# Two-layer cross-attention transformer with sine and block-quantised FP4 feed-forward stages

A Trainium2 kernel in raw Bass, and a series of changes to it. Each change is traced through the code, then its result is given.

The kernel keeps the 32 row tiles of `x` in SBUF and runs `attention`, `ffn_sine` and `ffn_fp4` as software pipelines, in which each engine's `step(i)` works on several neighbouring tiles at once. In `attention` the tensor engine makes queries, scores, transposes of `shifted`, the `psO` products with `vblk` and the `psY` projection, while the scalar engine takes exponentials and the vector and gpsimd engines do maxima, normalisation and residuals. Before the loop the context is turned into keys and into the block-masked values `vblk`, through PSUM banks that the loop uses again later. `ffn_fp4` first transposes weight groups through five rotating banks and splits the first `LOWS` of them into high and low parts. Named semaphores with running counts order the engines; inside one engine the code relies on issue order and on further waits.

## The inputs

The reference program's inputs, by name, type and shape:

~~~text
x: float32 [4, 1024, 256]
ctx_1024: float32 [4, 77, 256]
mask_BxSxS2_ik0: int32 [4, 1024, 77]
L0_xattn_Wq: float32 [256, 256]
L0_xattn_bq: float32 [256]
L0_xattn_Wk: float32 [256, 256]
L0_xattn_bk: float32 [256]
L0_xattn_Wv: float32 [256, 256]
L0_xattn_bv: float32 [256]
L0_xattn_Wo: float32 [256, 256]
L0_xattn_bo: float32 [256]
L0_ffn_W1: float32 [256, 1024]
L0_ffn_b1: float32 [1024]
L0_ffn_quantum_phases: float32 [1024]
L0_ffn_quantum_weights_real: float32 [1024]
L0_ffn_quantum_weights_imag: float32 [1024]
L0_ffn_W2: float32 [1024, 256]
L0_ffn_b2: float32 [256]
L1_xattn_W_kv: float32 [256, 512]
L1_xattn_b_kv: float32 [512]
L1_xattn_W_q: float32 [256, 256]
L1_xattn_b_q: float32 [256]
L1_xattn_W_o: float32 [256, 256]
L1_xattn_b_o: float32 [256]
L1_ffn_w_gate: float32 [704, 256]
L1_ffn_w_up: float32 [704, 256]
L1_ffn_w_down: float32 [256, 704]
~~~

## The kernel

This version passes the check below. Parts that the changes do not touch are left out, as marked.

~~~python
from contextlib import ExitStack
import concourse.bass as bass
from concourse import mybir
P = 128
ALU = mybir.AluOpType
ACT = mybir.ActivationFunctionType
AX = mybir.AxisListType
F32 = mybir.dt.float32
BF16 = mybir.dt.bfloat16
I32 = mybir.dt.int32
F32R = mybir.dt.float32r
B, S, D, KV = 4, 1024, 256, 77
H, HD = 16, 16
FF0, FF1 = 1024, 704
KC = D // P
R = S // P
T = B * R
HK = H * KV
NCH = -(-HK // P)
HKP = NCH * P
CH = [c * P // KV for c in range(NCH)]
NJ = 3
VW = HD + 1
QB = 16
V_SLOTS = [(c, h, max(CH[c], 8 * h), min(CH[c] + NJ, 8 * h + 8)) for c in range(NCH) for h in range(KC)
           if CH[c] < 8 * h + 8 and CH[c] + NJ > 8 * h]
DVE_KEYS = 5
NF1 = -(-FF1 // P)
SCORE_BANKS = [(0, 6), (6, 12), (12, 16)]
EXP_GROUPS = [(0, 4), (4, 8), (8, 10)]
MAGIC = 1.5 * 2.0 ** 23
TWO_PI = 6.283185307179586
PI_IN = 3.1415925
MASKED = -1e20
ATT_FIRST, ATT_LAST, ATT_LOOP_FROM, ATT_LOOP_TO = -3, T + 2, 5, T - 3
GU_COLS = 2 * NF1 * D
W4_COLS = GU_COLS + KC * NF1 * P
W4_PIECES = ATT_LOOP_TO - ATT_LOOP_FROM
PIECE = W4_COLS // W4_PIECES
PB = PIECE // QB
assert PB * QB * W4_PIECES == W4_COLS
C_BQ, C_BK, C_BV, C_B1, C_TH, C_WR, C_WI, C_END = 0, 4, 8, 12, 20, 28, 36, 44
def valid(t, n=T):
    return not isinstance(t, int) or 0 <= t < n
def wait(eng, sem, count):
    if not isinstance(count, int) or count > 0:
        eng.wait_ge(sem, count)
def run_steps(step, first, last, loop_from, before_loop=None):
    for i in range(first, last):
        if i == loop_from and before_loop:
            before_loop()
        step(i, i % 2)
def build(nc, x_in, ctx_in, mask_in, att0_in, att1_in, w1_in, w2_in, w4_in, cols_in, rows_in,
          blockmask_in, headmask_in, ident_in, out):
    with ExitStack() as ctx:
        def sb(name, shape, dt=F32):
            return ctx.enter_context(nc.sbuf_tensor(name, shape, dt))
        def sem(name):
            return ctx.enter_context(nc.semaphore(name))
# ... lines 60 to 79 left out
        def own(stack, name, shape, dt=F32):
            g[name] = stack.enter_context(nc.sbuf_tensor(name, shape, dt))
# ... lines 82 to 99 left out
class Context:
    def __init__(self, nc, sem, g, l, ctx, psK, psVT, psV):
# ... lines 102 to 106 left out
        self.kTs = ctx.enter_context(nc.sbuf_tensor(f"b{l}_kTs", [P, 2, KC, B * KV], F32R))
        self.vT = ctx.enter_context(nc.sbuf_tensor(f"b{l}_vT", [P, KC, B, 3 * KV], F32))
# ... lines 109 to 115 left out
    def value_products(self, pe):
        nc, l, ctxT, wat, cols = self.nc, self.l, self.g["ctxT"], self.g["wat"][self.l], self.g["cols"]
        for h in range(KC):
            for k in range(KC):
                mm = nc.tensor.matmul(self.psVT[h][:, 0:B * KV], wat[:, k, 3 * D + h * P:3 * D + (h + 1) * P],
                                      ctxT[:, k, :], start=(k == 0), stop=(k == KC - 1))
            mm.then_inc(self.vT_mm, 1)
        for k in range(KC):
            mm = nc.tensor.matmul(self.psV[1][:, 0:D],
                                  cols[:, C_BV + 2 * l + k:C_BV + 2 * l + k + 1].broadcast_to([P, P]),
                                  wat[:, k, 2 * D:3 * D], start=(k == 0), stop=(k == KC - 1))
        mm.then_inc(self.bias_mm, 1)
    def value_transposes(self, pe):
        pe.wait_ge(self.vT_ready, KC)
        for n, (c, h, _, _) in enumerate(V_SLOTS):
            if n == 1:
                pe.wait_ge(self.bias_done, 1)
            if n >= 2:
                pe.wait_ge(self.vblk_done, n - 1)
            off = (c * P) % KV
            for b in range(B):
                mm = self.nc.tensor.transpose(self.psV[n % 2][:, b * P:(b + 1) * P], self.vT[:, h, b, off:off + P],
                                              self.g["ident"][:])
            mm.then_inc(self.v_mm, 1)
    def key_copies(self, act):
        bk = C_BK + 2 * self.l
        for h in range(KC):
            act.wait_ge(self.k_mm, h + 1)
            self.nc.scalar.activation(self.kTs[:, 0, h, :], self.psK[h][:, 0:B * KV], ACT.Identity,
                                      bias=self.g["cols"][:, bk + h:bk + h + 1]).then_inc(self.k_high, 1)
    def value_copies(self, act):
        for h in range(KC):
            act.wait_ge(self.vT_mm, h + 1)
            self.nc.scalar.copy(self.vT[:, h].rearrange("p b (r k) -> p b r k", r=3),
                                self.psVT[h][:, 0:B * KV].rearrange("p (b k) -> p b k", b=B).unsqueeze(2)
                                .broadcast_to([P, B, 3, KV])).then_inc(self.vT_ready, 1)
    def projection_high(self, act):
        self.nc.scalar.copy(self.g[f"wo{self.l}"][:, 0], self.g["wat"][self.l][:, :, 2 * D:3 * D]).then_inc(self.wo_high, 1)
    def head_block(self, b, n):
        return (self.g[f"kblk{self.l}"][:, :, b, :, n * KV:(n + 1) * KV],
# ... lines 156 to 161 left out
    def first_keys_on_vector(self, dve):
        dve.wait_ge(self.k_low, KC)
        for n in range(DVE_KEYS):
            dst, src, mask = self.head_block(0, n)
            self.nc.vector.tensor_scalar(dst, src, mask, None, ALU.mult).then_inc(self.first_keys, 1)
    def later_keys(self, act, n):
        dst, src, mask = self.head_block(1 + n // 8, n % 8)
        self.nc.scalar.activation(dst, src, ACT.Copy, scale=mask).then_inc(self.more_keys, 1)
# ... lines 170 to 182 left out
    def projection_low(self, dve):
        l, g = self.l, self.g
        dve.wait_ge(self.wo_high, 1)
        self.nc.vector.tensor_tensor(g[f"wo{l}"][:, 1], g["wat"][l][:, :, 2 * D:3 * D], g[f"wo{l}"][:, 0].bitcast(F32),
                                     ALU.subtract)
    def values(self, dve):
        nc, l, g = self.nc, self.l, self.g
        vb = g["vblk"][:].rearrange("p b (n w) -> p b n w", w=VW)
        if l == 0:
            nc.vector.tensor_copy(vb[:, :, :, HD:VW],
                                  g["blockmask"][:, :].unsqueeze(1).unsqueeze(3).broadcast_to([P, B, NCH * NJ, 1]))
        for n, (c, h, h0, h1) in enumerate(V_SLOTS):
            dve.wait_ge(self.v_mm, n + 1)
            i0, width, col = c * NJ + h0 - CH[c], h1 - h0, (h0 - 8 * h) * HD
            nc.vector.tensor_tensor(
                vb[:, :, i0:i0 + width, 0:HD],
                self.psV[n % 2][:].rearrange("p (b n) -> p b n", b=B)[:, :, col:col + width * HD]
                .rearrange("p b (n w) -> p b n w", w=HD),
                g["blockmask"][:, i0:i0 + width].unsqueeze(1).unsqueeze(3).broadcast_to([P, B, width, HD]),
                ALU.mult).then_inc(self.vblk_done, 1)
class Inputs:
    def __init__(self, nc, sem, g, ctx):
        self.nc, self.g = nc, g
        self.in_cols, self.in_const, self.in_ctx, self.in_wk, self.in_w0, self.ang_link, self.ang_ready, self.sin_ready = (
            sem(n) for n in ("in_cols", "in_const", "in_ctx", "in_wk", "in_w0", "ang_link", "ang_ready", "sin_ready"))
        self.expo_set = sem("expo_set")
        self.ang = ctx.enter_context(nc.sbuf_tensor("ang", [P, 4, 16], F32))
        self.linked = 0
# ... lines 211 to 241 left out
    def sines(self, act):
        act.wait_ge(self.ang_ready, 1)
        self.nc.scalar.activation(self.ang[:, 3, :], self.ang[:, 2, :], ACT.Sin).then_inc(self.sin_ready, 1)
# ... lines 245 to 264 left out
    def coefficients(self, dve):
        nc, ang, cols, thb = self.nc, self.ang, self.g["cols"], self.g["thb"]
        sn, cs = ang[:, 0, 0:8], ang[:, 0, 8:16]
        dve.wait_ge(self.sin_ready, 1)
        self.link(dve, nc.vector.tensor_tensor(cs, ang[:, 3, 8:16], cols[:, C_WR:C_WR + 8], ALU.mult))
        self.link(dve, nc.vector.tensor_tensor(sn, ang[:, 3, 0:8], cols[:, C_WI:C_WI + 8], ALU.mult))
        self.link(dve, nc.vector.tensor_tensor(sn, sn, cs, ALU.add))
        self.link(dve, nc.vector.scalar_tensor_tensor(self.g["coef"][:], sn, 0.1, cols[:, C_WI:C_WI + 8], ALU.mult,
                                                      ALU.mult))
        self.link(dve, nc.vector.tensor_scalar(thb[:], thb[:], 1.0 / TWO_PI, None, ALU.mult))
def w_high_parts(nc, act, g, n):
    src, high, _ = w_quarter(g, n)
    act.wait_ge(g["in_ffn"], 32)
    nc.scalar.copy(high, src).then_inc(g["w_high"], 1)
def w_low_parts(nc, dve, g, n):
    src, high, low = w_quarter(g, n)
    dve.wait_ge(g["w_high"], n + 1)
    nc.vector.tensor_tensor(low, src, high.bitcast(F32), ALU.subtract).then_inc(g["w_split"], 1)
# ... lines 283 to 287 left out
def w4_piece(g, n):
    return g["w4"][:, bass.ds(n * PIECE, PIECE)]
def by_block(ap):
    return ap.rearrange("p (b q) -> p b q", q=QB)
def w4_scales(nc, dve, g, n, u, part):
    sc, inv, neg = (g["w4scale"][:, u, e, :] for e in range(3))
    if part == 0:
        nc.vector.tensor_reduce(sc, by_block(w4_piece(g, n)), AX.X, ALU.max, apply_absolute_value=True
                                ).then_inc(g["w4_max"], 1)
    elif part == 1:
        dve.wait_ge(g["w4_max"], n + 1)
        nc.vector.tensor_scalar(sc, sc, 1.0 / 6.0, 1e-12, ALU.mult, ALU.max).then_inc(g["w4_scale"], 1)
    elif part == 2:
        dve.wait_ge(g["w4_scale"], n + 1)
        nc.vector.reciprocal(inv, sc).then_inc(g["w4_inv"], 1)
        nc.vector.tensor_scalar(neg, sc, -1.0, None, ALU.mult)
    else:
        dve.wait_ge(g["w4_inv"], n + 1)
        nc.vector.tensor_scalar(inv, inv, 1.0 - 2.0 ** -22, None, ALU.mult).then_inc(g["w4_scaled"], 1)
def w4_scale_up(nc, pool, g, n, u):
    pool.wait_ge(g["w4_scaled"], n + 1)
# ... lines 309 to 327 left out
def attention(nc, sem, l, g):
# ... lines 329 to 331 left out
    ROW = 2 * l
    with ExitStack() as ctx:
        def sb(name, shape, dt=F32):
            return ctx.enter_context(nc.sbuf_tensor(f"a{l}_{name}", shape, dt))
        def ps(name, shape, dt=F32):
            return ctx.enter_context(nc.psum_tensor(f"a{l}_{name}", shape, dt))
# ... lines 338 to 355 left out
        psS = [ps(f"psS{n}", [P, 512]) for n in range(3)]
        psT = [ps(f"psT{n}", [P, 512]) for n in range(2)]
        psO = ps("psO", [P, 512])
        psQ = ps("psQ", [P, 512])
        psY = ps("psY", [P, 512])
        pad_set, st_set, mv_ready, ve_set, rstd_ready, xhat_ready, bias_added = (sm(n) for n in (
            "pad_set", "st_set", "mv_ready", "ve_set", "rstd_ready", "xhat_ready", "bias_added"))
        xT_mm, xT_copied, q_mm, q_high, score_mm, mx_set, shifted_ready, prob_mm, prob_ready = (sm(n) for n in (
            "xT_mm", "xT_copied", "q_mm", "q_high", "score_mm", "mx_set", "shifted_ready", "prob_mm", "prob_ready"))
        q_low, oT_low, wo = sm("q_low"), sm("oT_low"), g[f"wo{l}"]
        pv_mm, rden_set, on_ready, oT_mm, oT_high, y_mm, x_done = (sm(n) for n in (
            "pv_mm", "rden_set", "on_ready", "oT_mm", "oT_high", "y_mm", "x_done"))
        FIRST, LAST, LOOP_FROM, LOOP_TO = ATT_FIRST, ATT_LAST, ATT_LOOP_FROM, ATT_LOOP_TO
        assert LOOP_FROM + 2 < R
        def piece_of(i):
            return i - LOOP_FROM if l == 0 and LOOP_FROM <= i < LOOP_TO else None
        def quarter_of(i):
            return i if l == 0 and 0 <= i < 4 else None
        context = Context(nc, sem, g, l, ctx, psS[0:2], psT, (psO, psY))
        inputs = Inputs(nc, sem, g, ctx) if l == 0 else None
        KEY_STEPS = 12
        with nc.Block() as block:
            @block.vector
            def _(dve):
                def outputs(t, u):
                    wait(dve, pv_mm, t + 1)
                    o = psO[:, 0:H * VW].rearrange("p (h w) -> p h w", w=VW)
                    nc.vector.reciprocal(rden[:, u, :].unsqueeze(2), o[:, :, HD:VW]).then_inc(rden_set, 1)
                    wait(dve, rden_set, t + 1)
                    wait(dve, oT_mm, t - 1)
                    nc.vector.tensor_tensor(on[:, u, :].rearrange("p (h d) -> p h d", d=HD), o[:, :, 0:HD],
                                            rden[:, u, :].unsqueeze(2).broadcast_to([P, H, HD]),
                                            ALU.mult).then_inc(on_ready, 1)
                def row_max(t, u, n):
                    h0, h1 = SCORE_BANKS[n]
# ... lines 391 to 404 left out
                def residual(t):
                    wait(dve, y_mm, t + 1)
                    wait(dve, bias_added, t + 1)
                    nc.vector.tensor_tensor(x[:, t, :], x[:, t, :], psY[:, 0:D], ALU.add).then_inc(x_done, 1)
                def normalise(t, u):
                    wait(dve, rstd_ready, t + 1)
# ... lines 411 to 413 left out
                def step(i, u):
# ... lines 415 to 422 left out
                    if valid(i - 2):
                        wait(dve, oT_high, i - 1)
                        nc.vector.tensor_tensor(oTs[:, u, 1, :], psY[:, 0:KC * P], oTs[:, u, 0, :].bitcast(F32),
                                                ALU.subtract).then_inc(oT_low, 1)
# ... lines 427 to 444 left out
                    if valid(i + 1):
# ... lines 446 to 451 left out
                        last.then_inc(q_low, 1)
                    if piece_of(i) is not None:
                        w4_scales(nc, dve, g, piece_of(i), u, 2)
                    if valid(i + 2):
                        normalise(i + 2, u)
                    if piece_of(i) is not None:
                        w4_scales(nc, dve, g, piece_of(i), u, 3)
                    if valid(i + 3):
                        nc.vector.bn_aggr(mv[:, v, :], st[:, v, :]).then_inc(mv_ready, 1)
                    if quarter_of(i) is not None:
                        w_low_parts(nc, dve, g, quarter_of(i))
                    if valid(i - 2):
                        residual(i - 2)
                    if piece_of(i) is not None:
                        w4_powers(nc, dve, g, piece_of(i), u)
                nc.vector.memset(shifted[:, 0, HK:HKP], 0.0).then_inc(pad_set, 1)
                nc.vector.memset(shifted[:, 1, HK:HKP], 0.0).then_inc(pad_set, 1)
                def masks(b):
                    part = slice(b * R * KV, (b + 1) * R * KV)
                    if b == 0:
                        dve.wait_ge(g["in_mask"], 16 * B)
                    nc.vector.tensor_scalar(mb[:, part], mask[:, part], 0.0, MASKED, ALU.is_equal, ALU.mult
                                            ).then_inc(mb_set, 1)
                if inputs:
                    inputs.angles(dve)
                step(-3, 1)
                context.key_lows(dve)
                step(-2, 0)
                if inputs:
                    dve.wait_ge(inputs.in_const, 16 * 4)
                context.first_keys_on_vector(dve)
                context.bias_row(dve)
                if l:
                    masks(0)
                step(-1, 1)
                context.values(dve)
                for i in range(0, LAST):
                    step(i, i % 2)
                    if i == 0:
                        context.projection_low(dve)
                    if i == 0 and inputs:
                        inputs.coefficients(dve)
                    if l and 0 < i < B:
                        masks(i)
            if l == 0:
                @block.sync
                def _(sp):
                    inputs.loads(sp)
                    sp.wait_ge(g["w_split"], 4)
                    sp.dma_start(g["w4"][:], g["w4_in"]).then_inc(g["in_w4"], 16)
            if l:
                @block.sync
                def _(sp):
                    for b in range(B):
                        sp.dma_start(mask[:, b * R * KV:(b + 1) * R * KV],
                                     g["mask_in"][b].rearrange("(p r) k -> p (r k)", r=R)).then_inc(g["in_mask"], 16)
            @block.gpsimd
            def _(pool):
                def step(i, u):
                    t = i + 3
                    if piece_of(i) is not None:
                        w4_scale_up(nc, pool, g, piece_of(i), u)
                    if valid(t):
                        v = 1 - u
                        wait(pool, mv_ready, t + 1)
                        nc.gpsimd.tensor_tensor(rstd[:, v, :], mv[:, v, 1:2], expo[:, 1:2], ALU.add).then_inc(ve_set, 1)
                        wait(pool, ve_set, t + 1)
                        nc.gpsimd.tensor_tensor(rstd[:, v, :], rstd[:, v, :], expo[:, 0:1], ALU.pow
                                                ).then_inc(rstd_ready, 1)
                    if valid(t - 1):
                        wait(pool, xhat_ready, t)
                        if t == 1:
                            pool.wait_ge(context.bias_done, 1)
                        nc.gpsimd.tensor_tensor(x[:, t - 1, :], x[:, t - 1, :], rows[:, ROW, :], ALU.add
                                                ).then_inc(bias_added, 1)
                    if piece_of(i) is not None:
                        w4_rounding(nc, pool, g, piece_of(i), u)
                if inputs:
                    inputs.fill(pool)
                for i in range(FIRST, LAST):
                    step(i, i % 2)
            @block.scalar
            def _(act):
                def step(i, u):
                    v = 1 - u
                    if valid(i + 1):
                        t = i + 1
                        wait(act, xT_mm, t + 1)
                        wait(act, q_mm, t - 1)
                        nc.scalar.copy(xTs[:, v, :], psQ[:, 0:KC * P]).then_inc(xT_copied, 1)
                    if valid(i - 2):
                        t = i - 2
                        wait(act, oT_mm, t + 1)
                        wait(act, y_mm, t - 1)
                        nc.scalar.copy(oTs[:, u, 0, :], psY[:, 0:KC * P]).then_inc(oT_high, 1)
                    if quarter_of(i) is not None:
                        w_high_parts(nc, act, g, quarter_of(i))
                    for n, (c0, c1) in enumerate(EXP_GROUPS):
                        t = i - 1
                        if valid(t):
                            wait(act, prob_mm, 3 * t + n + 1)
                            if n == 0:
                                wait(act, pv_mm, t - 1)
                            nc.scalar.activation(prob[:, v, c0 * P:c1 * P], psT[(3 * v + n) % 2][:, 0:(c1 - c0) * P],
                                                 ACT.Exp, scale=scale).then_inc(prob_ready, 1)
                        if n == 0 and valid(i + 1):
                            t = i + 1
                            wait(act, q_mm, t + 1)
                            wait(act, score_mm, 3 * (t - 1))
                            for k in range(KC):
                                last = nc.scalar.activation(qTs[:, v, 0, k, :], psQ[:, k * P:(k + 1) * P], ACT.Identity,
                                                            bias=cols[:, C_BQ + 2 * l + k:C_BQ + 2 * l + k + 1])
                            last.then_inc(q_high, 1)
                if inputs:
                    inputs.constants(act)
                    inputs.sines(act)
                    act.wait_ge(inputs.in_const, 16 * 4)
                if l:
                    act.wait_ge(g["in_w1"], 16)
                context.key_copies(act)
                context.first_keys_on_scalar(act)
                for i in range(FIRST, 0):
                    step(i, i % 2)
                context.value_copies(act)
                context.projection_high(act)
                for i in range(0, LAST):
                    step(i, i % 2)
                    if i < KEY_STEPS:
                        context.later_keys(act, 2 * i)
                        context.later_keys(act, 2 * i + 1)
            @block.tensor
            def _(pe):
                def scores(t, u):
                    wait(pe, q_low, t + 1)
                    if t == 0:
                        pe.wait_ge(context.first_keys, 8)
                    elif t % R == 0:
                        pe.wait_ge(context.more_keys, 8 * (t // R))
                    if l and t % R == 0:
                        pe.wait_ge(mb_set, t // R + 1)
                    for n, (h0, h1) in enumerate(SCORE_BANKS):
# ... lines 593 to 606 left out
                def transpose_pair(dst, src, done):
                    for k in range(KC):
                        mm = nc.tensor.transpose(dst[:, k * P:(k + 1) * P], src[:, k * P:(k + 1) * P], ident[:])
                    mm.then_inc(done, 1)
                def queries(t, u):
                    if valid(t):
                        wait(pe, xT_copied, t + 1)
                        for h in range(KC):
                            for k in range(KC):
                                mm = nc.tensor.matmul(psQ[:, h * P:(h + 1) * P], wat[:, k, h * P:(h + 1) * P],
                                                      xTs[:, u, k * P:(k + 1) * P],
                                                      start=(k == 0), stop=(k == KC - 1))
                        mm.then_inc(q_mm, 1)
                def step(i, u):
                    v = 1 - u
                    if valid(i):
                        scores(i, u)
                    if valid(i + 1):
                        t = i + 1
                        wait(pe, xhat_ready, t + 1)
                        wait(pe, q_low, t)
                        transpose_pair(psQ, xhat[:, v, :], xT_mm)
                    if valid(i - 2):
                        t = i - 2
                        wait(pe, on_ready, t + 1)
                        wait(pe, x_done, t)
                        transpose_pair(psY, on[:, u, :], oT_mm)
                    if valid(i - 1):
                        t = i - 1
                        for n, (c0, c1) in enumerate(EXP_GROUPS):
                            if n == 0:
                                wait(pe, pad_set, 2)
                                wait(pe, shifted_ready, 3 * t + 3)
                            wait(pe, prob_ready, 3 * t + n - 1)
                            for c in range(c0, c1):
                                mm = nc.tensor.transpose(psT[(3 * v + n) % 2][:, (c - c0) * P:(c - c0 + 1) * P],
                                                         shifted[:, v, c * P:(c + 1) * P], ident[:])
                            mm.then_inc(prob_mm, 1)
                            if n == 0:
                                queries(i + 1, v)
                    else:
                        queries(i + 1, v)
                    if valid(i - 2):
                        t = i - 2
                        wait(pe, oT_low, t + 1)
                        terms = [(k, a, b) for k in range(KC) for a, b in ((1, 0), (0, 1), (0, 0))]
                        for m, (k, a, b) in enumerate(terms):
                            mm = nc.tensor.matmul(psY[:, 0:D], oTs[:, u, a, k * P:(k + 1) * P], wo[:, b, k, :],
                                                  start=(m == 0), stop=(m == len(terms) - 1))
                        mm.then_inc(y_mm, 1)
                    if valid(i - 1):
                        t = i - 1
                        wait(pe, on_ready, t)
                        if t == 0:
                            pe.wait_ge(context.vblk_done, len(V_SLOTS))
                        for c in range(NCH):
                            for n, (c0, _) in enumerate(EXP_GROUPS):
                                if c == c0:
                                    wait(pe, prob_ready, 3 * t + n + 1)
                            n = min(NJ, H - CH[c])
                            mm = nc.tensor.matmul(psO[:, CH[c] * VW:(CH[c] + n) * VW], prob[:, v, c * P:(c + 1) * P],
                                                  vblk[:, t // R, c * NJ * VW:(c * NJ + n) * VW],
                                                  start=(c == 0), stop=(c == NCH - 1), skip_group_check=True)
                        mm.then_inc(pv_mm, 1)
                if inputs:
                    pe.wait_ge(inputs.in_ctx, 16)
                    pe.wait_ge(inputs.in_wk, 16)
                else:
                    pe.wait_ge(g["in_w1"], 16)
                context.key_products(pe)
                if inputs:
                    pe.wait_ge(inputs.in_cols, 16)
                    pe.wait_ge(inputs.in_const, 16 * 4)
                    pe.wait_ge(inputs.in_w0, 32)
                context.value_products(pe)
                for i in range(FIRST, 0):
                    step(i, i % 2)
                context.value_transposes(pe)
                for i in range(0, LAST):
                    step(i, i % 2)
def ffn_sine(nc, sem, g):
    x, ident, cols, rows, expo = (g[n] for n in ("x", "ident", "cols", "rows", "expo"))
    w1, w2, coef, thb = g["w1"], g["w2"], g["coef"], g["thb"]
    G = 4
    NG = T // G
    NF = FF0 // P
    N = G * P
    AHEAD = 3
    with ExitStack() as ctx:
        def sb(name, shape, dt=F32):
            return ctx.enter_context(nc.sbuf_tensor(f"s_{name}", shape, dt))
        def ps(name, shape, dt=F32):
            return ctx.enter_context(nc.psum_tensor(f"s_{name}", shape, dt))
        def sm(name):
            return sem(f"s_{name}")
        st = sb("st", [P, G, 6])
        mv = sb("mv", [P, G, 2])
# ... lines 704 to 721 left out
        FIRST, LAST, LOOP_FROM, LOOP_TO = -2, NG + 1, 2, NG - 2
        def at(s, f):
            return s + f // NF, f % NF
        with nc.Block() as block:
            @block.vector
            def _(dve):
                def residual(s):
                    wait(dve, hid_used, NF * (s + 1))
                    wait(dve, bias_added, G * (s + 1))
                    for b in range(2):
                        xs = x[:, bass.ds(s * G + 2 * b, 2), :]
                        nc.vector.tensor_tensor(xs, xs, psY[b][:], ALU.add).then_inc(x_done, 1)
                def normalise(s, q):
                    t = s * G + q
# ... lines 736 to 778 left out
            def _(pool):
                def step(s, u):
                    for f in range(NF):
                        if valid(s, NG):
                            wait(pool, hid_full, NF * s + f + 1)
                            nc.gpsimd.tensor_tensor(hid[:, f % 4, 1, :], full[:, f % 2, :],
                                                    hid[:, f % 4, 0, :].bitcast(F32), ALU.subtract
                                                    ).then_inc(hid_low, 1)
                        q = f - (NF - G)
                        if q >= 0 and valid(s + 2, NG):
                            t = (s + 2) * G + q
                            wait(pool, mv_ready, t + 1)
                            nc.gpsimd.tensor_tensor(rstd[:, q, :], mv[:, q, 1:2], expo[:, 1:2], ALU.add).then_inc(ve_set, 1)
                            wait(pool, ve_set, t + 1)
                            nc.gpsimd.tensor_tensor(rstd[:, q, :], rstd[:, q, :], expo[:, 0:1], ALU.pow
                                                    ).then_inc(rstd_ready, 1)
                        if q < 0 and valid(s + 1, NG):
                            t = (s + 1) * G + f
                            wait(pool, xhat_ready, t + 1)
                            nc.gpsimd.tensor_tensor(x[:, t, :], x[:, t, :], rows[:, 1, :], ALU.add
                                                    ).then_inc(bias_added, 1)
                run_steps(step, FIRST, LAST, LOOP_FROM)
            @block.scalar
            def _(act):
                def step(s, u):
                    for f in range(NF):
                        s1, f1 = at(s, f + 1)
                        if valid(s1, NG):
                            n = NF * s1 + f1
                            wait(act, red_ready, n + 1)
                            wait(act, pre_ready, n - 1)
                            nc.scalar.activation(sine[:, f1 % 2, :], arg[:, f1 % 4, :], ACT.Sin, scale=2.0 * PI_IN
                                                 ).then_inc(sine_ready, 1)
                        if valid(s, NG):
                            n = NF * s + f
                            wait(act, pre_ready, n + 1)
                            wait(act, hid_used, n - 3)
                            wait(act, hid_low, n - 1)
                            b1 = cols[:, C_B1 + f:C_B1 + f + 1]
                            nc.scalar.activation(hid[:, f % 4, 0, :], pre[:, f % 2, :], ACT.Relu, bias=b1)
                            nc.scalar.activation(full[:, f % 2, :], pre[:, f % 2, :], ACT.Relu, bias=b1
                                                 ).then_inc(hid_full, 1)
                        if f == 2 and valid(s + 1, NG):
                            wait(act, xT_mm, s + 2)
                            for k in range(KC):
                                nc.scalar.copy(xTs[:, 1 - u, 0, k, :], psX[k][:].rearrange("p q n -> p (q n)")
                                               ).then_inc(xT_high, 1)
                        s2, f2 = at(s, f + AHEAD)
                        if valid(s2, NG):
                            n = NF * s2 + f2
                            wait(act, h_mm, n + 1)
                            wait(act, sine_ready, n - 3)
                            nc.scalar.activation(arg[:, f2 % 4, :], psH[f2 % 4][:], ACT.Identity,
                                                 bias=thb[:, f2:f2 + 1], scale=0.1 / TWO_PI).then_inc(arg_ready, 1)
                run_steps(step, FIRST, LAST, LOOP_FROM)
            @block.tensor
            def _(pe):
                PARTS = ((1, 0), (0, 1), (0, 0))
                def step(s, u):
                    for f in range(NF):
# ... lines 839 to 851 left out
                        if valid(s0, NG):
                            wait(pe, hid_low, NF * s0 + f0 + 1)
                            for q in range(G):
                                if f0 == 0 and q % 2 == 0:
                                    wait(pe, x_done, 2 * (s0 - 1) + q // 2 + 1)
                                for a, b in PARTS:
                                    mm = nc.tensor.matmul(psY[q // 2][:, q % 2, :],
# ... lines 859 to 870 left out
def ffn_fp4(nc, sem, g):
    x, ident, expo, w4, wgu, wdT, out = (g[n] for n in ("x", "ident", "expo", "w4", "wgu", "wdT", "out"))
    NX, NH = D // QB, FF1 // QB
    OUT_TILES = 4
    SG = 4
    NG = T // SG
    KICK = 1.5 * 2.0 ** 22
    SEGMENTS = ((0, 512), (512, 1024), (1024, 2 * FF1))
    HTA = 4
    with ExitStack() as ctx:
        def sb(name, shape, dt=F32):
            return ctx.enter_context(nc.sbuf_tensor(f"f_{name}", shape, dt))
        def ps(name, shape, dt=F32):
            return ctx.enter_context(nc.psum_tensor(f"f_{name}", shape, dt))
# ... lines 885 to 923 left out
        FIRST, LAST = -10, T + 3
# ... lines 925 to 936 left out
        LOWS = 2 * 2 * KC
# ... lines 938 to 942 left out
        with nc.Block() as block:
            @block.vector
            def _(dve):
# ... lines 946 to 950 left out
                def residual(t):
                    wait(dve, y_mm, t + 1)
                    nc.vector.tensor_tensor(x[:, t, :], x[:, t, :], psY[:, 0:D], ALU.subtract).then_inc(x_done, 1)
                def x_powers(t, u):
                    wait(dve, xval_ready, t + 1)
# ... lines 956 to 1011 left out
                def weight_low(n):
                    wait(dve, w_copied, n + 1)
                    nc.vector.tensor_tensor(groups[n][1][1], banks[n % 5][:, 0:groups[n][2]],
                                            groups[n][1][0].bitcast(F32), ALU.subtract).then_inc(w_low, 1)
                def step(i):
                    if valid(i):
                        hidden(i, i % 2)
                        ham_set = h_largest(i, i % 2)
                    if valid(i + 4):
                        xam_set = x_largest(i + 4)
                    if valid(i):
                        hscale_set = h_scale(i % 2, ham_set)
                        h_inverse(i % 2, hscale_set)
                    if valid(i - 1):
                        h_rounded(i - 1, (i - 1) % 2)
                    if valid(i):
                        h_exponents(i, i % 2)
                    if valid(i + 4):
                        xscale_set = x_scale(i + 4, xam_set)
                    if valid(i + 3):
                        x_powers(i + 3, (i + 3) % 2)
                    if valid(i - 2):
                        residual(i - 2)
                    if valid(i + 10):
                        st_set = kept(nc.vector.bn_stats(st[:, i % 2, :], x[:, i + 10, :]))
                    if valid(i + 2):
                        x_low(i + 2, i % 2)
                    if valid(i + 4):
                        x_inverse(i + 4, xscale_set)
                    if valid(i + 10):
                        dve.wait_ge(dve_own, st_set)
                        nc.vector.bn_aggr(mv[:, i + 10, :], st[:, i % 2, :]).then_inc(mv_ready, 1)
                    if i % SG == 2 and valid(i + 6):
                        shifts((i + 6) // SG)
# ... lines 1046 to 1091 left out
                def step(i):
                    if valid(i):
                        h_up(i, i % 2)
                    wait(pool, hexp_set, min(i + 1, T))
                    wait(pool, xpow_ready, min(i + 4, T))
                    if valid(i - 1):
                        h_down(i - 1, (i - 1) % 2)
                    if valid(i + 3):
                        x_sum(i + 3, (i + 3) % 2)
                        x_rounded(i + 3, (i + 3) % 2)
                        x_down(i + 3, (i + 3) % 2)
                    if valid(i + 4):
                        x_up(i + 4, i % 2)
                    if i % SG == 1 and valid(i + 7):
                        deviations((i + 7) // SG)
# ... lines 1107 to 1109 left out
            def _(act):
                LOWER = 1.0 - 2.0 ** -22
# ... lines 1112 to 1122 left out
                def x_high(t, u):
                    wait(act, xT_mm, t + 1)
                    wait(act, gu_mm, 2 * t - 2)
                    nc.scalar.copy(xTs[:, u, 0, :], psX).then_inc(xT_high, 1)
                def h_kick(t, u):
                    if t == 0:
# ... lines 1129 to 1137 left out
                def hT_copies(t, u):
                    wait(act, hT_mm, 2 * t + 1)
                    wait(act, y_mm, t - 1)
                    nc.scalar.copy(hTs[:, u, 0:HTA * P], psA[:]).then_inc(hT_copied, 1)
                def hT_rest(t, u):
                    wait(act, hT_mm, 2 * t + 2)
                    nc.scalar.copy(hTs[:, u, HTA * P:], psB[:, 0:256]).then_inc(hT_copied, 1)
                def weight_copy(n):
                    wait(act, w_mm, n + 1)
                    nc.scalar.copy(groups[n][1][0], banks[n % 5][:, 0:groups[n][2]]).then_inc(w_copied, 1)
                def step(i):
                    if valid(i - 2):
                        hT_copies(i - 2, i % 2)
                    if valid(i + 3):
                        x_lowered(i + 3)
                    if valid(i - 2):
                        hT_rest(i - 2, i % 2)
                    if valid(i):
                        h_lowered(i, i % 2)
                    if valid(i + 5):
                        normalise(i + 5, (i + 5) % 2)
                    if valid(i + 2):
                        x_high(i + 2, i % 2)
                    if valid(i):
                        h_kick(i, i % 2)
                    if valid(i + 1):
                        silus(i + 1, (i + 1) % 2)
                for n in range(LOWS):
                    weight_copy(n)
                for i in range(FIRST, LAST):
                    step(i)
                    if i == -5:
                        for n in range(LOWS, len(groups)):
                            weight_copy(n)
            @block.tensor
            def _(pe):
                TERMS = [(k, a, b) for k in range(KC) for a, b in ((1, 0), (0, 1), (0, 0))]
                def products(u, segment):
                    n0, n1 = SEGMENTS[segment]
                    for n, (k, a, b) in enumerate(TERMS):
                        mm = nc.tensor.matmul(psGU[:, n0:n1], xTs[:, u, a, k * P:(k + 1) * P], wgu[:, b, k, n0:n1],
                                              start=(n == 0), stop=(n == len(TERMS) - 1))
                    return mm
                def step(i):
                    u = i % 2
# ... lines 1183 to 1186 left out
                    if valid(i - 3):
                        t = i - 3
                        wait(pe, x_done, t)
                        wait(pe, hT_copied, 2 * t + 1)
                        for c in range(NF1):
                            if c == HTA:
                                wait(pe, hT_copied, 2 * t + 2)
                            mm = nc.tensor.matmul(psY[:, 0:D], hTs[:, 1 - u, c * P:(c + 1) * P], wdT[:, c, :],
                                                  start=(c == 0), stop=(c == NF1 - 1))
                        mm.then_inc(y_mm, 1)
                    if valid(i + 1):
                        wait(pe, xres_ready, i + 2)
# ... lines 1199 to 1223 left out
                for n, (parts, _, _) in enumerate(groups):
                    wait(pe, w_copied, n - 4)
                    wait(pe, w_low, min(n - 4, LOWS))
                    for q, src in enumerate(parts):
                        mm = nc.tensor.transpose(banks[n % 5][:, q * P:(q + 1) * P], src, ident[:])
                    mm.then_inc(w_mm, 1)
                wait(pe, w_copied, len(groups))
                wait(pe, w_low, LOWS)
                for i in range(FIRST, LAST):
                    step(i)
            @block.sync
            def _(sp):
                for t in range(0, T, OUT_TILES):
                    b, r = t // R, t % R
                    sp.wait_ge(x_done, t + OUT_TILES)
                    sp.dma_start(out[b].rearrange("(p r) d -> p r d", r=R)[:, r:r + OUT_TILES, :],
                                 x[:, t:t + OUT_TILES, :]).then_inc(stored, 16)
                sp.wait_ge(stored, 16 * (T // OUT_TILES))
def kernel(x, ctx_1024, mask_BxSxS2_ik0, L0_xattn_Wq, L0_xattn_bq, L0_xattn_Wk, L0_xattn_bk, L0_xattn_Wv, L0_xattn_bv,
# ... lines 1243 to 1249 left out
    def chunked(v):
        return np.asarray(v).reshape(-1, P).T
    def by_rows(w, width):
        w = np.asarray(w)
        w = np.concatenate([w, np.zeros((-w.shape[0] % P, w.shape[1]), f32)], axis=0)
# ... lines 1255 to 1284 left out
    for name, a in arrays.items():
        a = np.ascontiguousarray(a)
        feeds[f"in_{name}"] = a
        args.append(nc.dram_tensor(f"in_{name}", a.shape, mybir.dt.from_np(a.dtype), kind="ExternalInput").ap())
    args.append(nc.dram_tensor("out_x", (B, S, D), F32, kind="ExternalOutput").ap())
# ... lines 1290 to 1293 left out
~~~

## The check

Each version is built for the chip and then run in the instruction-level simulator with its race detector on. The run must end, and the outputs must be finite and agree with the reference within bounds. A version can fail by a data race (a PSUM bank conflict among them), a semaphore race, a deadlock, NaN or inf, wrong values, a read of memory that it has not written, or a refusal by the build. The simulator fills memory that was never written with NaN and refuses most reads of bytes that still belong to an earlier tile.

## Change 1, to the kernel above

~~~diff
--- before.py
+++ after.py
@@ -130,11 +130,11 @@
         for n, (c, h, _, _) in enumerate(V_SLOTS):
             if n == 1:
                 pe.wait_ge(self.bias_done, 1)
-            if n >= 2:
-                pe.wait_ge(self.vblk_done, n - 1)
+            if n >= 4:
+                pe.wait_ge(self.vblk_done, n - 3)
             off = (c * P) % KV
             for b in range(B):
-                mm = self.nc.tensor.transpose(self.psV[n % 2][:, b * P:(b + 1) * P], self.vT[:, h, b, off:off + P],
+                mm = self.nc.tensor.transpose(self.psV[n % 4][:, b * P:(b + 1) * P], self.vT[:, h, b, off:off + P],
                                               self.g["ident"][:])
             mm.then_inc(self.v_mm, 1)
     def key_copies(self, act):
@@ -196,7 +196,7 @@
             i0, width, col = c * NJ + h0 - CH[c], h1 - h0, (h0 - 8 * h) * HD
             nc.vector.tensor_tensor(
                 vb[:, :, i0:i0 + width, 0:HD],
-                self.psV[n % 2][:].rearrange("p (b n) -> p b n", b=B)[:, :, col:col + width * HD]
+                self.psV[n % 4][:].rearrange("p (b n) -> p b n", b=B)[:, :, col:col + width * HD]
                 .rearrange("p b (n w) -> p b n w", w=HD),
                 g["blockmask"][:, i0:i0 + width].unsqueeze(1).unsqueeze(3).broadcast_to([P, B, width, HD]),
                 ALU.mult).then_inc(self.vblk_done, 1)
@@ -369,9 +369,9 @@
         assert LOOP_FROM + 2 < R
         def piece_of(i):
             return i - LOOP_FROM if l == 0 and LOOP_FROM <= i < LOOP_TO else None
-        def quarter_of(i):
-            return i if l == 0 and 0 <= i < 4 else None
-        context = Context(nc, sem, g, l, ctx, psS[0:2], psT, (psO, psY))
+        def quarters_of(i):
+            return {1: (0,), 2: (1,), 3: (2, 3)}.get(i, ()) if l == 0 else ()
+        context = Context(nc, sem, g, l, ctx, psS[0:2], psT, (psO, psY, *psT))
         inputs = Inputs(nc, sem, g, ctx) if l == 0 else None
         KEY_STEPS = 12
         with nc.Block() as block:
@@ -458,8 +458,8 @@
                         w4_scales(nc, dve, g, piece_of(i), u, 3)
                     if valid(i + 3):
                         nc.vector.bn_aggr(mv[:, v, :], st[:, v, :]).then_inc(mv_ready, 1)
-                    if quarter_of(i) is not None:
-                        w_low_parts(nc, dve, g, quarter_of(i))
+                    for n in quarters_of(i):
+                        w_low_parts(nc, dve, g, n)
                     if valid(i - 2):
                         residual(i - 2)
                     if piece_of(i) is not None:
@@ -484,12 +484,13 @@
                 if l:
                     masks(0)
                 step(-1, 1)
-                context.values(dve)
                 for i in range(0, LAST):
                     step(i, i % 2)
                     if i == 0:
+                        context.values(dve)
+                    if i == 1:
                         context.projection_low(dve)
-                    if i == 0 and inputs:
+                    if i == 4 and inputs:
                         inputs.coefficients(dve)
                     if l and 0 < i < B:
                         masks(i)
@@ -544,8 +545,8 @@
                         wait(act, oT_mm, t + 1)
                         wait(act, y_mm, t - 1)
                         nc.scalar.copy(oTs[:, u, 0, :], psY[:, 0:KC * P]).then_inc(oT_high, 1)
-                    if quarter_of(i) is not None:
-                        w_high_parts(nc, act, g, quarter_of(i))
+                    for n in quarters_of(i):
+                        w_high_parts(nc, act, g, n)
                     for n, (c0, c1) in enumerate(EXP_GROUPS):
                         t = i - 1
                         if valid(t):
@@ -573,9 +574,10 @@
                 for i in range(FIRST, 0):
                     step(i, i % 2)
                 context.value_copies(act)
-                context.projection_high(act)
                 for i in range(0, LAST):
                     step(i, i % 2)
+                    if i == 0:
+                        context.projection_high(act)
                     if i < KEY_STEPS:
                         context.later_keys(act, 2 * i)
                         context.later_keys(act, 2 * i + 1)
@@ -617,6 +619,10 @@
                                                       xTs[:, u, k * P:(k + 1) * P],
                                                       start=(k == 0), stop=(k == KC - 1))
                         mm.then_inc(q_mm, 1)
+                def attended(t, u):
+                    wait(pe, on_ready, t + 1)
+                    wait(pe, x_done, t)
+                    transpose_pair(psY, on[:, u, :], oT_mm)
                 def step(i, u):
                     v = 1 - u
                     if valid(i):
@@ -626,11 +632,8 @@
                         wait(pe, xhat_ready, t + 1)
                         wait(pe, q_low, t)
                         transpose_pair(psQ, xhat[:, v, :], xT_mm)
-                    if valid(i - 2):
-                        t = i - 2
-                        wait(pe, on_ready, t + 1)
-                        wait(pe, x_done, t)
-                        transpose_pair(psY, on[:, u, :], oT_mm)
+                    if valid(i - 2) and i != T:
+                        attended(i - 2, u)
                     if valid(i - 1):
                         t = i - 1
                         for n, (c0, c1) in enumerate(EXP_GROUPS):
@@ -646,6 +649,8 @@
                                 queries(i + 1, v)
                     else:
                         queries(i + 1, v)
+                    if i == T:
+                        attended(i - 2, u)
                     if valid(i - 2):
                         t = i - 2
                         wait(pe, oT_low, t + 1)
@@ -681,9 +686,10 @@
                 context.value_products(pe)
                 for i in range(FIRST, 0):
                     step(i, i % 2)
-                context.value_transposes(pe)
                 for i in range(0, LAST):
                     step(i, i % 2)
+                    if i == 0:
+                        context.value_transposes(pe)
 def ffn_sine(nc, sem, g):
     x, ident, cols, rows, expo = (g[n] for n in ("x", "ident", "cols", "rows", "expo"))
     w1, w2, coef, thb = g["w1"], g["w2"], g["coef"], g["thb"]
~~~

The change moves value transposes, `values` and both projection splits later, spreads `psV` over `psO`, `psY` and `psT`, regroups the weight quarters, and delays the tensor engine's `attended` at i == T. Two things are to be checked: whether the waits on `oT_mm` and `prob_ready` at i == T form no cycle, and whether `values` finishes reading `psT` before step 1's `shifted` transposes overwrite it.

At i == T the tensor engine's third group waits for `prob_ready` 3 * 31 + 2 - 1 = 94. The scalar engine gives 93 up to step(31), and the 94th is its first exponential of row 31, in step(32). In front of that exponential stands `wait(act, oT_mm, t + 1)` with t = 30, so 31. That count comes from `attended(30)`, now placed after the groups. Each engine waits for the other, so the first place closes a cycle, in step 32.

`V_SLOTS` has 11 entries, and slot 10 goes to `psV[10 % 4]`, which is `psT[0]`. Before writing it the tensor engine waits for `vblk_done` 7, so slots 7 to 10 can be unread when it enters step(1). There v = 0, and the first group of `shifted` transposes writes `psT[0]`. Its waits are `pad_set` 2, `shifted_ready` 3 and `prob_ready` -1, and none counts a read by `values`. The wait for `vblk_done` 11 stands after all three groups.

The vector engine's read of slot 10 and the transposes therefore meet in one bank, which the Trainium skill's PSUM page calls a collision. This is step 1, long before the cycle.

Verdict: it fails with a data race.

Result: the version failed with a data race.

~~~text
PsumBankConflict: PSUM bank conflict (core 0): DVE READ(a0_psT0) and the earlier PE WRITE(a0_psT0) both use PSUM bank 3, partitions 0-31, and nothing orders them: the earlier instruction is PE instruction #96 and engine DVE is only synchronized with PE instructions through #78. Two engines may not access one 2048-byte PSUM bank within the same 32-partition quadrant at the same time, reads included and whether or not their bytes overlap (here partitions 0-127 on PE and 0-127 on DVE): the bank is one single-ported RAM per partition and the hardware does not arbitrate. On trn2 the NEFF runs to completion and NRT reports TRAINIUM_NC_ERROR_TYPE_PSUM_COLLISION (NRT_EXEC_COMPLETED_WITH_ERR, code 1004), a colliding read can return corrupted data and a colliding Activation or DVE write is mostly dropped; measured for every pairing of a PE write, an Activation read or write and a DVE read or write in one block, clean across quadrants and across banks. Order the two with a semaphore wait, or put them on different banks. (neuron-cc's scheduler fences such pairs, in a pass concourse does not run; Tile serializes the accesses to each PSUM bank.)
[cut]
~~~

## Change 2, to the kernel above

~~~diff
--- before.py
+++ after.py
@@ -657,8 +657,6 @@
                     if valid(i - 1):
                         t = i - 1
                         wait(pe, on_ready, t)
-                        if t == 0:
-                            pe.wait_ge(context.vblk_done, len(V_SLOTS))
                         for c in range(NCH):
                             for n, (c0, _) in enumerate(EXP_GROUPS):
                                 if c == c0:
@@ -681,9 +679,10 @@
                 context.value_products(pe)
                 for i in range(FIRST, 0):
                     step(i, i % 2)
-                context.value_transposes(pe)
                 for i in range(0, LAST):
                     step(i, i % 2)
+                    if i == 0:
+                        context.value_transposes(pe)
 def ffn_sine(nc, sem, g):
     x, ident, cols, rows, expo = (g[n] for n in ("x", "ident", "cols", "rows", "expo"))
     w1, w2, coef, thb = g["w1"], g["w2"], g["coef"], g["thb"]
~~~

The change moves `value_transposes` after the tensor engine's `step(0)` and removes its wait on `vblk_done` before the first `psO` products. Two things are to be checked: whether the remaining waits order those products after the last `values` write to `vblk` and read of `psO`, and whether the tensor engine's `step(0)` needs nothing that the vector engine issues after `values`.

`V_SLOTS` has 11 entries. Before slot 10, `value_transposes` waits for `vblk_done` 9, so slots 0 to 8 are finished by then. The tensor engine's step(1) opens with `scores(1, u)`, whose `wait(pe, q_low, t + 1)` asks for 2. The vector engine makes that second increment in its step(0), under `if valid(i + 1):`, and step(0) follows `context.values(dve)` in its program. The Trainium skill says that VectorE's queue is strict FIFO and that an attached increment fires on completion. Slots 9 and 10, the mask column and the last read of `psO` are thus behind the tensor engine before its first product for t = 0.

In the tensor engine's step(0), `valid(i - 1)` and `valid(i - 2)` are false. Its printed waits are `q_low` 1, `first_keys` 8, `xhat_ready` 2, `xT_copied` 2 and, for the second layer, `mb_set` 1. The vector engine issues row 0's `q_low`, its five keys, `normalise(1, u)` and `masks(0)` by step(-1), all ahead of `values`. `xT_copied` comes from the scalar engine, which needs only `xT_mm` 2 from this same step. Step(0) finishes, the transposes follow, and `values` is fed.

Verdict: it passes the check.

Result: the version passed the check.

## Change 3, on top of change 2

~~~diff
--- before.py
+++ after.py
@@ -196,7 +196,7 @@
             i0, width, col = c * NJ + h0 - CH[c], h1 - h0, (h0 - 8 * h) * HD
             nc.vector.tensor_tensor(
                 vb[:, :, i0:i0 + width, 0:HD],
-                self.psV[n % 2][:].rearrange("p (b n) -> p b n", b=B)[:, :, col:col + width * HD]
+                self.psV[n % 4][:].rearrange("p (b n) -> p b n", b=B)[:, :, col:col + width * HD]
                 .rearrange("p b (n w) -> p b n w", w=HD),
                 g["blockmask"][:, i0:i0 + width].unsqueeze(1).unsqueeze(3).broadcast_to([P, B, width, HD]),
                 ALU.mult).then_inc(self.vblk_done, 1)
@@ -369,9 +369,9 @@
         assert LOOP_FROM + 2 < R
         def piece_of(i):
             return i - LOOP_FROM if l == 0 and LOOP_FROM <= i < LOOP_TO else None
-        def quarter_of(i):
-            return i if l == 0 and 0 <= i < 4 else None
-        context = Context(nc, sem, g, l, ctx, psS[0:2], psT, (psO, psY))
+        def quarters_of(i):
+            return {1: (0,), 2: (1,), 3: (2, 3)}.get(i, ()) if l == 0 else ()
+        context = Context(nc, sem, g, l, ctx, psS[0:2], psT, (psO, psY, *psT))
         inputs = Inputs(nc, sem, g, ctx) if l == 0 else None
         KEY_STEPS = 12
         with nc.Block() as block:
@@ -458,8 +458,8 @@
                         w4_scales(nc, dve, g, piece_of(i), u, 3)
                     if valid(i + 3):
                         nc.vector.bn_aggr(mv[:, v, :], st[:, v, :]).then_inc(mv_ready, 1)
-                    if quarter_of(i) is not None:
-                        w_low_parts(nc, dve, g, quarter_of(i))
+                    for n in quarters_of(i):
+                        w_low_parts(nc, dve, g, n)
                     if valid(i - 2):
                         residual(i - 2)
                     if piece_of(i) is not None:
@@ -484,12 +484,13 @@
                 if l:
                     masks(0)
                 step(-1, 1)
-                context.values(dve)
                 for i in range(0, LAST):
                     step(i, i % 2)
                     if i == 0:
+                        context.values(dve)
+                    if i == 1:
                         context.projection_low(dve)
-                    if i == 0 and inputs:
+                    if i == 4 and inputs:
                         inputs.coefficients(dve)
                     if l and 0 < i < B:
                         masks(i)
@@ -532,6 +533,10 @@
                     step(i, i % 2)
             @block.scalar
             def _(act):
+                def attended_high(t, u):
+                    wait(act, oT_mm, t + 1)
+                    wait(act, y_mm, t - 1)
+                    nc.scalar.copy(oTs[:, u, 0, :], psY[:, 0:KC * P]).then_inc(oT_high, 1)
                 def step(i, u):
                     v = 1 - u
                     if valid(i + 1):
@@ -539,13 +544,10 @@
                         wait(act, xT_mm, t + 1)
                         wait(act, q_mm, t - 1)
                         nc.scalar.copy(xTs[:, v, :], psQ[:, 0:KC * P]).then_inc(xT_copied, 1)
-                    if valid(i - 2):
-                        t = i - 2
-                        wait(act, oT_mm, t + 1)
-                        wait(act, y_mm, t - 1)
-                        nc.scalar.copy(oTs[:, u, 0, :], psY[:, 0:KC * P]).then_inc(oT_high, 1)
-                    if quarter_of(i) is not None:
-                        w_high_parts(nc, act, g, quarter_of(i))
+                    if valid(i - 2) and i != T:
+                        attended_high(i - 2, u)
+                    for n in quarters_of(i):
+                        w_high_parts(nc, act, g, n)
                     for n, (c0, c1) in enumerate(EXP_GROUPS):
                         t = i - 1
                         if valid(t):
@@ -562,6 +564,8 @@
                                 last = nc.scalar.activation(qTs[:, v, 0, k, :], psQ[:, k * P:(k + 1) * P], ACT.Identity,
                                                             bias=cols[:, C_BQ + 2 * l + k:C_BQ + 2 * l + k + 1])
                             last.then_inc(q_high, 1)
+                    if i == T:
+                        attended_high(i - 2, u)
                 if inputs:
                     inputs.constants(act)
                     inputs.sines(act)
@@ -573,9 +577,10 @@
                 for i in range(FIRST, 0):
                     step(i, i % 2)
                 context.value_copies(act)
-                context.projection_high(act)
                 for i in range(0, LAST):
                     step(i, i % 2)
+                    if i == 0:
+                        context.projection_high(act)
                     if i < KEY_STEPS:
                         context.later_keys(act, 2 * i)
                         context.later_keys(act, 2 * i + 1)
@@ -617,6 +622,10 @@
                                                       xTs[:, u, k * P:(k + 1) * P],
                                                       start=(k == 0), stop=(k == KC - 1))
                         mm.then_inc(q_mm, 1)
+                def attended(t, u):
+                    wait(pe, on_ready, t + 1)
+                    wait(pe, x_done, t)
+                    transpose_pair(psY, on[:, u, :], oT_mm)
                 def step(i, u):
                     v = 1 - u
                     if valid(i):
@@ -626,17 +635,16 @@
                         wait(pe, xhat_ready, t + 1)
                         wait(pe, q_low, t)
                         transpose_pair(psQ, xhat[:, v, :], xT_mm)
-                    if valid(i - 2):
-                        t = i - 2
-                        wait(pe, on_ready, t + 1)
-                        wait(pe, x_done, t)
-                        transpose_pair(psY, on[:, u, :], oT_mm)
+                    if valid(i - 2) and i != T:
+                        attended(i - 2, u)
                     if valid(i - 1):
                         t = i - 1
                         for n, (c0, c1) in enumerate(EXP_GROUPS):
                             if n == 0:
                                 wait(pe, pad_set, 2)
                                 wait(pe, shifted_ready, 3 * t + 3)
+                                if t == 0:
+                                    pe.wait_ge(context.vblk_done, len(V_SLOTS))
                             wait(pe, prob_ready, 3 * t + n - 1)
                             for c in range(c0, c1):
                                 mm = nc.tensor.transpose(psT[(3 * v + n) % 2][:, (c - c0) * P:(c - c0 + 1) * P],
@@ -646,6 +654,8 @@
                                 queries(i + 1, v)
                     else:
                         queries(i + 1, v)
+                    if i == T:
+                        attended(i - 2, u)
                     if valid(i - 2):
                         t = i - 2
                         wait(pe, oT_low, t + 1)
~~~

The change makes `values` index `psV` modulo 4 over `psO`, `psY` and `psT`, moves it and the projection splits later, adds an earlier `vblk_done` wait, and delays `attended` and `attended_high` at i == T. Two things are to be checked: whether `values` reads, for every n, the bank that `value_transposes` wrote, and whether the three engines' waits at i == T form no cycle.

`psV` is now `(psO, psY, *psT)`, but `value_transposes` still writes `self.psV[n % 2]` and for n >= 2 still waits for `vblk_done` n - 1. Slots 0 and 1 agree on both sides, in `psO` and `psY`. Slot 2 is transposed into `psO`, while `values`, after `v_mm` 3, reads `self.psV[n % 4]`, which is `psT[0]`.

Until then only `value_products` has written `psT[0]`, through `psVT`, in columns 0 to B * KV - 1 = 307. The transposes of `shifted` start in step(1), after `value_transposes`. Slot 2 is c = 2, h = 0, heads 3 to 5, so `col` is 48 and 48 columns are read from each block of 128. Batches 0 and 1 lie within the written part. Batch 2 reads columns 304 to 351 and batch 3 reads 432 to 479, mostly or wholly unwritten. The first place breaks here, with the wrong bank and columns that nothing filled.

At i == T the chain runs one way: the groups and the exponentials of row 31, then `attended(30)`, `attended_high(30)`, `oT_low` and the projection. No exponential waits for `oT_mm` 31, so the printed waits form no cycle there.

Verdict: it reads memory that it has not written, or goes out of bounds.

Result: the version read memory that it had not written, or went out of bounds.

~~~text
RuntimeError: Attempt to read data for psum tensor a0_psT0 (id: 4) accessed memory that's partially uninitialized
~~~

## Change 4, to the kernel above

~~~diff
--- before.py
+++ after.py
@@ -573,9 +573,10 @@
                 for i in range(FIRST, 0):
                     step(i, i % 2)
                 context.value_copies(act)
-                context.projection_high(act)
                 for i in range(0, LAST):
                     step(i, i % 2)
+                    if i == 0:
+                        context.projection_high(act)
                     if i < KEY_STEPS:
                         context.later_keys(act, 2 * i)
                         context.later_keys(act, 2 * i + 1)
@@ -617,6 +618,10 @@
                                                       xTs[:, u, k * P:(k + 1) * P],
                                                       start=(k == 0), stop=(k == KC - 1))
                         mm.then_inc(q_mm, 1)
+                def attended(t, u):
+                    wait(pe, on_ready, t + 1)
+                    wait(pe, x_done, t)
+                    transpose_pair(psY, on[:, u, :], oT_mm)
                 def step(i, u):
                     v = 1 - u
                     if valid(i):
~~~

The change moves `projection_high` on the scalar engine from before the loop to after `step(0)`, and defines a tensor-engine helper `attended` that is not called. Two things are to be checked: whether the scalar engine's `step(0)` needs nothing that the vector engine issues after its wait on `wo_high`, and whether the first `psY` products reading `wo` are ordered after both halves are written.

`projection_low` runs on the vector engine after its step(0) and begins with `dve.wait_ge(self.wo_high, 1)`. On the scalar engine step(0) now precedes `projection_high`. There `valid(i - 1)` and `valid(i - 2)` are false, and the waits are `xT_mm` 2, `in_ffn` 32 in the first layer, and `q_mm` 2. The tensor engine's step(0) makes both counts from `xhat_ready` 2, `q_low` 1, the first keys, `xT_copied` 2 and, in the second layer, `mb_set` 1; `value_transposes`, in front of it, needs `vblk_done` 9 from `values`. The vector engine's share of these is issued ahead of its step(0), and `xT_copied` is the scalar engine's own. Of what is printed, nothing issued behind the `wo_high` wait is needed, so the scalar engine reaches `projection_high` and frees the vector engine.

The tensor engine first reads `wo` in its step(2), for t = 0, after `wait(pe, oT_low, t + 1)`. The first `oT_low` increment belongs to the vector engine's step(2), two steps after `projection_low`. The Trainium skill states that VectorE's queue is strict FIFO, so the low half is written ahead of it. The high half is complete earlier still, since `projection_low` waited for its `wo_high`. `attended` is defined and never called, so it emits no instruction.

Verdict: it passes the check.

Result: the version passed the check.

## Change 5, to the kernel above

~~~diff
--- before.py
+++ after.py
@@ -1166,9 +1166,8 @@
                     weight_copy(n)
                 for i in range(FIRST, LAST):
                     step(i)
-                    if i == -5:
-                        for n in range(LOWS, len(groups)):
-                            weight_copy(n)
+                    if FIRST + 5 <= i < FIRST + 5 + len(groups) - 7:
+                        weight_copy(i - FIRST + 2)
             @block.tensor
             def _(pe):
                 TERMS = [(k, a, b) for k in range(KC) for a, b in ((1, 0), (0, 1), (0, 0))]
~~~

The change replaces the burst of `weight_copy` calls at i == -5 with one call per step from `FIRST + 5`, of index `i - FIRST + 2`. Two things are to be checked: whether each group is copied exactly once, so that `w_copied` counts match group indices and `banks` reuse, and whether no scalar step before the last copy waits on tensor-engine steps held behind `w_copied`.

`LOWS` is 2 * 2 * KC = 8, so the loop `for n in range(LOWS):` already copies groups 0 to 7. `FIRST` is -10, and the new condition first holds at i = -5, where `i - FIRST + 2` is 7. Group 7 is therefore copied a second time, into the same `groups[7][1][0]`, one of the high parts that `products` reads from `wgu`, from the same `banks[2]`. The only wait in `weight_copy(7)` is `wait(act, w_mm, n + 1)`, which asks for 8 both times. It was met before the first copy and says nothing about that copy's completion. Two writes of one stretch of `wgu` stand with no printed wait between them that counts the first, and the first place breaks at i == -5.

The counts shift as well. The scalar engine makes 8 + `len(groups)` - 7 = `len(groups)` + 1 increments. After the repeat each count stands for one group fewer, so `wait(pe, w_copied, len(groups))` is met before the last group's copy.

At the second place, the first printed scalar wait on the tensor engine's steps is `wait(act, xT_mm, t + 1)` in `x_high(0, u)`, at i = -2. The repeated write comes three steps earlier, so it is what decides.

Verdict: it fails with a data race.

Result: the version failed with a data race.

~~~text
RaceCondition: Single-core race (core 0)
WRITE(wgu) without proper synchronization with prior op WRITE(wgu) which is Activation instruction #802, but this WRITE is only synchronized with Activation instructions through #798.
Prior Instruction I-13588 : ACT TensorCopy wait:S[f_w_mm]>=8 out=[dt.float32r@wgu_set+2496:[[5632, 128], [1, 320]]] in=[dt.float32@f_psGU_set+1024:[[1536, 128], [1, 320]]]  update:S[f_w_copied]++1
Current Instruction I-13592 : ACT TensorCopy wait:S[f_w_mm]>=8 out=[dt.float32r@wgu_set+2496:[[5632, 128], [1, 320]]] in=[dt.float32@f_psGU_set+1024:[[1536, 128], [1, 320]]]  update:S[f_w_copied]++1
~~~
